# A change to a kernel

A Trainium2 kernel in raw Bass. Each change is traced through the code before it is run; then its result is given, and at the end why.

## The inputs

From the reference program:

~~~python
kernel_name = 'mk_xattn_ffn_d1_seqx_r8_1c924b'
~~~

The reference program's inputs, by name, type and shape:

~~~text
x: float32 [128, 64, 128]
ctx_1024: float32 [128, 64, 128]
L0_xattn_Wq: float32 [128, 8]
L0_xattn_bq: float32 [8]
L0_xattn_Wout: float32 [128, 128]
L0_xattn_bout: float32 [128]
L0_ffn_ln1_g: float32 [128]
L0_ffn_ln1_b: float32 [128]
L0_ffn_Wqkv: float32 [128, 384]
L0_ffn_bqkv: float32 [384]
L0_ffn_Wo: float32 [128, 128]
L0_ffn_bo: float32 [128]
L0_ffn_ln2_g: float32 [128]
L0_ffn_ln2_b: float32 [128]
L0_ffn_gate_w: float32 [128, 8]
L0_ffn_W1: float32 [8, 128, 512]
L0_ffn_b1: float32 [8, 512]
L0_ffn_W2: float32 [8, 512, 128]
L0_ffn_b2: float32 [8, 128]
L0_ffn_rW1: float32 [128, 512]
L0_ffn_rb1: float32 [512]
L0_ffn_rW2: float32 [512, 128]
L0_ffn_rb2: float32 [128]
L0_ffn_coef_w: float32 [128, 2]
L0_ffn_coef_b: float32 [2]
~~~

## The kernel

This version passes the check below. Parts that the changes do not touch are left out, as marked.

~~~python
from contextlib import ExitStack
import concourse.bass as bass
from concourse import mybir
F32 = mybir.dt.float32
BF16 = mybir.dt.bfloat16
I32 = mybir.dt.int32
U16 = mybir.dt.uint16
ALU = mybir.AluOpType
ACT = mybir.ActivationFunctionType
AX = mybir.AxisListType
P = 128
B, L, D = 128, 64, 128
NT = B * L // P
GT = 4
NG = NT // GT
GB = GT * P // L
IB = 4
DQ = 8
H, DH = 16, 8
E = 8
FF = 512
FC = FF // P
SLOTS = NT + E
K_TOP = 11
EPS = 1e-5
NEG = -3.0e38
# ... lines 27 to 34 stand in the diff
C_MK = C_MQ + 4
C_BA = C_MK + 2
NCOL = C_BA + 1
def groups(eng, step, first, last, lo, hi, n=2):
    assert lo % n == 0 and hi % n == 0
    for g in range(first, lo):
        step(g, g % n)
    with eng.Fori(0, (hi - lo) // n) as i:
        for k in range(n):
            step(i * n + (lo + k), k)
    for g in range(hi, last + 1):
        step(g, g % n)
def valid(g, n=NG):
    return not isinstance(g, int) or 0 <= g < n
def wait(eng, sem, count, most=NG):
    if isinstance(count, int):
        count = min(count, most)
        if count <= 0:
            return
    eng.wait_ge(sem, count)
def nth(g, par, most=NG, n=2):
# ... lines 56 to 60 left out
def build(nc, a, out):
    ctx = ExitStack()
    with ctx:
        def sb(name, shape, dt=F32, scope=ctx):
            return scope.enter_context(nc.sbuf_tensor(name, shape, dt))
        def sem(name):
            return ctx.enter_context(nc.semaphore(name))
        bank = [ctx.enter_context(nc.psum_tensor(f"bank{i}", [P, 512], F32)) for i in range(6)]
        pair = ctx.enter_context(nc.psum_tensor("pair", [P, 2, 512], F32))
        corr_dram = nc.dram_tensor("corr_dram", [L, 2 * L], F32, kind="Internal").ap()
        shift_dram = nc.dram_tensor("shift_dram", [1, 2 * L], F32, kind="Internal").ap()
        xs_dram = nc.dram_tensor("xs_dram", [SLOTS * P, XW], F32, kind="Internal").ap()
        xt_dram = nc.dram_tensor("xt_dram", [NG, P, GT * P], F32, kind="Internal").ap()
        cols = sb("cols", [P, NCOL])
        ident = sb("ident", [P, P])
        ones = sb("ones", [P, P])
        x3 = sb("x3", [P, NT, D])
        xh2 = sb("xh2", [P, NT, XW])
        logits = sb("logits", [P, NT, E + 2])
        coefb = sb("coefb", [P, 2])
        s_const = sem("s_const")
        x2_dram = nc.dram_tensor("x2_dram", [B * L, D], F32, kind="Internal").ap()
        K = dict(x2_dram=x2_dram, nc=nc, a=a, out=out, sb=sb, sem=sem, bank=bank, pair=pair, cols=cols, ident=ident,
                 ones=ones, x3=x3, xh2=xh2, xt_dram=xt_dram, logits=logits, coefb=coefb, s_const=s_const,
                 corr_dram=corr_dram, shift_dram=shift_dram, xs_dram=xs_dram)
        with ExitStack() as mid:
            vts = sb("vts", [P, NT, 2, 4], scope=mid)
# ... lines 88 to 94 stand in the diff
                gc=sb("gc", [P, E + 2], scope=mid),
# ... lines 96 to 103 stand in the diff
                s_c2=sem("s_c2"), s_xi=[sem(f"s_xi{i}") for i in range(2)])
            with ExitStack() as scope:
                correlate(K, scope, vts, m2, cvec, wo, vm)
            with ExitStack() as scope:
                attention(K, scope, vts, m2, cvec, wo, vm)
        with ExitStack() as scope:
            experts(K, scope)
def correlate(K, scope, vts, m2, cvec, wo, vm):
    nc, a, bank, cols, ident, ones = K["nc"], K["a"], K["bank"], K["cols"], K["ident"], K["ones"]
    s_const, s_c2, sem = K["s_const"], K["s_c2"], K["sem"]
    corr_dram, shift_dram = K["corr_dram"], K["shift_dram"]
    def sb(name, shape, dt=F32):
        return K["sb"](name, shape, dt, scope)
# ... lines 117 to 121 left out
    xin = sb("xin1", [P, IB, GT, D])
# ... lines 123 to 134 left out
    s_x, s_c = ([sem(f"{n}{i}") for i in range(IB)] for n in ("c_x", "c_c"))
    d_nh, d_bs, d_st, d_norm, d_wq = (sem(n) for n in ("c_nh", "c_bs", "c_st", "c_norm", "c_wq"))
    p_ve, p_rs = sem("c_ve"), sem("c_rs")
    t_c, t_x, t_mm = sem("c_tc"), sem("c_tx"), sem("c_mm")
    e_c, e_x, e_kq = sem("c_ec"), sem("c_ex"), sem("c_ekq")
    NCONST = 6
    s_constp = sem("s_constp")
    x_src = a["x"].rearrange("(t p) d -> p t d", p=P)
    c_src = a["ctx"].rearrange("(t p) d -> p t d", p=P)
    with nc.Block() as block:
        @block.sync
        def _(sp):
            sp.dma_start(ident[:], a["ident"]).then_inc(s_const, 16)
            sp.dma_start(wq8[:], a["wq8"]).then_inc(s_const, 16)
            def load(g, buf):
                wait(sp, t_c, g - IB + 1)
                sp.dma_start(cin[:, buf], c_src[:, bass.ds(g * GT, GT), :]).then_inc(s_c[buf], 16)
                wait(sp, d_norm, g - IB + 1)
                sp.dma_start(xin[:, buf], x_src[:, bass.ds(g * GT, GT), :]).then_inc(s_x[buf], 16)
# ... lines 154 to 160 stand in the diff
                sp.dma_start(K["xin"][:, g], x_src[:, bass.ds(g * GT, GT), :]).then_inc(K["s_xi"][g], 16)
        @block.gpsimd
        def _(pool):
            pool.dma_start(cols[:], a["cols"]).then_inc(s_constp, 16)
            pool.dma_start(sel[:], a["sel"]).then_inc(s_constp, 16)
            pool.dma_start(wout[:], a["wout_rev"]).then_inc(s_constp, 16)
            pool.dma_start(bo_bc[:], a["bo"].partition_broadcast(P)).then_inc(s_constp, 16)
            pool.dma_start(wo[:], a["wo"]).then_inc(s_constp, 16)
            pool.dma_start(K["coefb"][:], a["coef_b"].partition_broadcast(P)).then_inc(s_constp, 16)
            pool.wait_ge(d_nh, 1)
            def rstd(g, buf):
# ... lines 172 to 180 left out
        def _(dve):
# ... lines 182 to 190 left out
            def step(g, buf):
# ... lines 192 to 194 left out
                if valid(g + 1):
                    wait(dve, s_x[nxt], nth(g + 1, nxt, NG, IB), 16 * NG)
                    wait(dve, d_st, g)
                    for t in range(GT):
                        last = nc.vector.bn_stats(st6[:, o, t], xin[:, nxt, t])
# ... lines 200 to 206 left out
                if valid(g):
                    wait(dve, p_rs, g + 1)
                    wait(dve, t_x, g - 1)
                    for t in range(GT):
                        last = nc.vector.tensor_scalar(xn[:, par, t], xin[:, buf, t], mv[:, par, t, 0:1],
                                                       rs[:, par, t:t + 1], ALU.subtract, ALU.mult)
# ... lines 213 to 215 left out
        def _(act):
            act.wait_ge(s_constp, 16 * NCONST)
            def keep(blk4):
                for w in range(2):
                    last = nc.scalar.activation(kqT[:, w, bass.ds(blk4 * (P // 4), P)], bank[4 + w][:, 0:P],
                                                ACT.Identity, bias=cols[:, C_BA:C_BA + 1])
                last.then_inc(e_kq, 4)
            def step(g, buf):
# ... lines 224 to 227 left out
                wait(act, t_c, g + 1)
                nc.scalar.copy(cT[:, par], bank[par][:]).then_inc(e_c, 1)
                wait(act, t_x, g + 1)
                nc.scalar.copy(xT[:, par], bank[2 + par][:]).then_inc(e_x, 1)
# ... lines 232 to 235 left out
        def _(pe):
            pe.wait_ge(s_const, 32)
            pe.wait_ge(d_wq, 2)
            def step(g, buf):
                par = buf % 2
                if valid(g):
                    wait(pe, s_c[buf], nth(g, buf, NG, IB), 16 * NG)
                    wait(pe, e_c, g - 1)
                    for t in range(GT):
                        last = nc.tensor.transpose(bank[par][:, t * P:(t + 1) * P], cin[:, buf, t], ident[:])
                    last.then_inc(t_c, 1)
                if valid(g - 1):
# ... lines 248 to 253 left out
                    for w, src in enumerate((cT, xT)):
                        for t in range(GT):
                            last = nc.tensor.matmul(
                                bank[4 + w][t * 4 * DQ:(t + 1) * 4 * DQ, 0:P],
# ... lines 258 to 260 left out
                if valid(g):
                    wait(pe, d_norm, g + 1)
                    wait(pe, e_x, g - 1)
                    for t in range(GT):
                        last = nc.tensor.transpose(bank[2 + par][:, t * P:(t + 1) * P], xn[:, par, t], ident[:])
# ... lines 266 to 281 left out
    m_g, m_v, m_cor, m_m2, m_cv = (sem(n) for n in ("m_g", "m_v", "m_cor", "m_m2", "m_cv"))
    m_g2, m_bv, m_link, m_ex, m_w, m_z = (sem(n) for n in ("m_g2", "m_bv", "m_link", "m_ex", "m_w", "m_z"))
    m_gd, m_gl, m_wd, m_wl, m_vm = (sem(n) for n in ("m_gd", "m_gl", "m_wd", "m_wl", "m_vm"))
    with nc.Block() as block:
# ... lines 286 to 300 left out
        def _(pool):
            pool.memset(vm[:], 0.0).then_inc(m_vm, 1)
        @block.tensor
        def _(pe):
            n = 0
            for blk in range(4):
                for b in range(2):
                    last = nc.tensor.matmul(bank[2][0:L, 0:L], kT[:, blk, b * L:(b + 1) * L],
# ... lines 309 to 311 left out
            for i in range(2):
                for blk in range(4):
                    for b in range(2):
                        c = (blk * 2 + b) * L
                        last = nc.tensor.matmul(bank[3][i * L:(i + 1) * L, c:c + L], kT[:, blk, b * L:(b + 1) * L],
# ... lines 317 to 319 left out
            nc.tensor.matmul(bank[1][:, 0:D], bvb[:], wo[:], start=True, stop=True).then_inc(m_cv, 1)
            pe.wait_ge(m_gl, 16)
            nc.tensor.matmul(bank[0][:, 0:L], ones[0:L, :], gs[:], start=True, stop=True).then_inc(m_cor, 1)
            pe.wait_ge(m_wl, 32)
            nc.tensor.matmul(bank[0][:, P:2 * P], circ[:], wout[:], start=True, stop=True).then_inc(m_m2, 1)
# ... lines 325 to 329 left out
        def _(dve):
            nc.vector.memset(circ[:], 0.0).then_inc(m_z, 1)
            nc.vector.tensor_scalar(bvb[:], ones[:], cols[:, C_BV:C_BV + 1], None, ALU.mult).then_inc(m_bv, 1)
            dve.wait_ge(m_g, 1)
            nc.vector.tensor_copy(g2[:], bank[2][0:L, 0:L].unsqueeze(1).broadcast_to([L, 2, L])).then_inc(m_g2, 1)
            dve.wait_ge(m_v, 1)
            for blk in range(4):
                nc.vector.tensor_copy(
                    vts[:, 16 * blk:16 * blk + 16].rearrange("p t b r -> p b t r"),
                    bank[3][:, blk * P:(blk + 1) * P].rearrange("p (b t r) -> p b t r", b=2, t=16))
            dve.wait_ge(m_cv, 1)
# ... lines 341 to 350 stand in the diff
            for h2 in range(2):
                nc.vector.tensor_tensor(K["bqm"][:, 4 + h2:5 + h2], cols[:, C_BK:C_BK + 1],
                                        cols[:, C_MK + h2:C_MK + h2 + 1], ALU.mult)
            links = [0]
            def link(ins):
                links[0] += 1
                ins.then_inc(m_link, 1)
                dve.wait_ge(m_link, links[0])
            dve.wait_ge(m_cor, 1)
            link(nc.vector.tensor_scalar(cor[:], bank[0][:, 0:L], 1.0 / (B * DQ), None, ALU.mult))
# ... lines 361 to 364 left out
            link(nc.vector.tensor_scalar(nmax[:], top[:, 0:1], -1.0, None, ALU.mult))
            link(nc.vector.match_replace(c3[:], top[:, 8:16], c2[:], NEG))
            link(nc.vector.tensor_tensor(c2[:], c3[:], cor[:], ALU.is_lt))
            dve.wait_ge(m_ex, 1)
            link(nc.vector.tensor_tensor(wsh[:], ew[:], c2[:], ALU.mult))
            link(nc.vector.tensor_reduce(wsum[:, 0:1], wsh[:], AX.X, ALU.add))
            link(nc.vector.reciprocal(wsum[:, 1:2], wsum[:, 0:1]))
            nc.vector.tensor_scalar(wrow[:], wsh[:].unsqueeze(1).broadcast_to([P, 2, L]), wsum[:, 1:2], None,
                                    ALU.mult).then_inc(m_w, 1)
            dve.wait_ge(m_m2, 1)
            nc.vector.tensor_copy(m2[:], bank[0][:, P:2 * P])
def attention(K, scope, vts, m2, cvec, wo, vm):
    nc, a, bank, pair, cols, ident = K["nc"], K["a"], K["bank"], K["pair"], K["cols"], K["ident"]
# ... lines 378 to 385 stand in the diff
    vtx = sb("vtx", [P, 2, GT * P])
    xnT = sb("xnT", [P, 2, GT * P])
    qm = sb("qm", [P, 2, GB, 4, L])
    km = sb("km", [P, 2, GB, 2, L])
# ... lines 390 to 396 stand in the diff
    mT = sb("mT", [32, 2, P], BF16)
    st6 = sb("st6a", [P, GT, 6])
    mv = sb("mva", [P, 2, GT, 2])
    st6b = sb("st6b", [P, GT, 6])
    mvb = sb("mvb", [P, GT, 2])
    rsb = sb("rsb", [P, GT])
    veb = sb("veb", [P, GT])
    pw = sb("pw", [P, 5, GT])
    rs = sb("rs", [P, 2, GT])
    r2 = sb("r2", [P, 2, GT])
    nhalf = sb("nhalf", [P, GT])
    eps = sb("eps", [P, GT])
# ... lines 409 to 427 stand in the diff
    p_xb, p_c, p_b, p_rsb, p_r, p_x3, p_xh2 = (sem("p_" + n) for n in "xb c b rsb r x3 xh2".split())
    NZ = SLOTS // GT
    z_dst = K["xs_dram"].rearrange("(t p) d -> p t d", p=P)
    LO, HI = 4, NG - 2
    FIRST, LAST = -2, NG + 2
    x_src = a["x"].rearrange("(t p) d -> p t d", p=P)
    with nc.Block() as block:
        @block.sync
        def _(sp):
            def step(g, par):
                if valid(g + 3) and not (isinstance(g, int) and g < -1):
                    wait(sp, d_x2, g + 2)
                    sp.dma_start(xin[:, 1 - par], x_src[:, bass.ds((g + 3) * GT, GT), :]).then_inc(s_xi[1 - par], 16)
# ... lines 441 to 443 left out
                if valid(g - 2):
                    wait(sp, e_x2n, g - 1)
                    sp.dma_start(xt_dram[bass.ds(g - 2, 1)].rearrange("g p c -> p (g c)"),
                                 x2nT[:, par]).then_inc(s_xt[par], 16)
                if valid(g + 2, NZ):
                    sp.dma_start(z_dst[:, bass.ds((g + 2) * GT, GT), :], blank[:]).then_inc(s_z, 16)
            sp.dma_start(K["out"][B * L:, :].rearrange("(t p) d -> p t d", p=P), blank[:, :, 0:D]).then_inc(s_z, 16)
# ... lines 451 to 456 left out
        def _(pool):
            pool.wait_ge(d_c, 1)
            bout_bc = bout[:].unsqueeze(1).broadcast_to([P, GT, D])
            cvec_bc = cvec[:].unsqueeze(1).broadcast_to([P, GT, D])
            def step(g, par):
                o = 1 - par
                if valid(g + 2):
                    wait(pool, s_xi[par], nth(g + 2, par), 16 * NG)
                    pool.tensor_tensor(xin[:, par], xin[:, par], bout_bc, ALU.add).then_inc(p_xb, 1)
# ... lines 466 to 471 left out
                if valid(g + 2):
                    wait(pool, d_st, g + 3)
                    wait(pool, d_x1, g + 1)
                    wait(pool, e_xh, g + 1)
# ... lines 476 to 480 left out
                    pool.tensor_tensor(pw[:, 1], rs[:, par], rs[:, par], ALU.mult).then_inc(p_c, 1)
                    wait(pool, p_c, n + 3, 5 * NG)
                    pool.tensor_tensor(pw[:, 2], pw[:, 1], mv[:, par, :, 1], ALU.mult).then_inc(p_c, 1)
# ... lines 484 to 495 left out
        def _(act):
            def xpose_max(T, t):
                if valid(T + 2, NT):
                    q = t % 2
                    wait(act, t_m, T + 3, NT)
                    wait(act, t_st, T + 1, NT)
                    nc.scalar.copy(mT[:, q], mps[0:32, :]).then_inc(e_mt, 1)
            def step(g, par):
                o = 1 - par
                for t in range(GT):
                    T = g * GT + t
                    if valid(T + 1, NT):
                        q = (t + 1) % 2
                        wait(act, t_st, T + 2, NT)
                        wait(act, t_pv, T, NT)
                        nc.scalar.activation(pt[:, q].rearrange("p r b c -> p (r b c)"),
                                             pair[:].rearrange("p r c -> p (r c)"), ACT.Exp).then_inc(e_exp, 1)
                    if t == 0 and valid(g + 2):
                        wait(act, t_a, g + 1)
                        nc.scalar.copy(
                            vtx[:, par].rearrange("p (t l r) -> p t l r", l=16, r=4),
                            vts[:, bass.ds((g + 2) * GT, GT)].rearrange("p t b r -> p (t b) r").unsqueeze(2)
                            .broadcast_to([P, GB, 16, 4])).then_inc(e_vtx, 1)
                    if t == 1 and valid(g + 1):
                        wait(act, t_k, g + 2)
                        wait(act, t_st, g * GT, NT)
                        wait(act, d_qb, g)
                        for h2 in range(2):
                            last = nc.scalar.activation(
                                km[:, o, :, h2], g1[:].rearrange("p (b k) -> p b k", b=GB), ACT.Identity,
                                bias=bqm[:, 4 + h2:5 + h2], scale=cols[:, C_MK + h2:C_MK + h2 + 1])
                        last.then_inc(e_km, 1)
                    if t == 3 and valid(g - 2):
                        wait(act, t_b2, g - 1)
                        wait(act, t_l, g - 3)
                        wait(act, s_xt[par], nth(g - 4, par), 16 * NG)
# ... lines 532 to 541 stand in the diff
                        wait(act, t_st, g * GT, NT)
                        wait(act, d_qb, g)
                        for hp in range(4):
                            last = nc.scalar.activation(
                                qm[:, o, :, hp], g0[:].rearrange("p (b q) -> p b q", b=GB), ACT.Identity,
                                bias=bqm[:, hp:hp + 1], scale=cols[:, C_MQ + hp:C_MQ + hp + 1])
                        last.then_inc(e_qm, 1)
                    if t == 3 and valid(g + 2):
                        wait(act, p_r, g + 3)
                        wait(act, d_x1, g + 3)
                        wait(act, t_b, g + 1)
                        for i in range(GT):
                            last = nc.scalar.activation(xh[:, par, i], x1[:, par, i], ACT.Copy,
                                                        scale=r2[:, par, i:i + 1])
                        last.then_inc(e_xh, 1)
            groups(act, step, FIRST, LAST, LO, HI)
        @block.vector
        def _(dve):
# ... lines 560 to 562 left out
            def maxima(T, t):
                if valid(T + 2, NT):
                    q = t % 2
                    wait(dve, t_s, T + 3, NT)
                    for r in range(2):
                        last = nc.vector.tensor_reduce(mx[:, q, 8 * r:8 * r + 8],
                                                       sbank[r][:].rearrange("p (n k) -> p n k", k=L), AX.X, ALU.max)
                    last.then_inc(d_max, 1)
                    wait(dve, d_max, T + 3, NT)
                    wait(dve, t_m, T + 1, NT)
                    nc.vector.tensor_scalar(mhl[:, q, 0:16], mx[:, q], -1.0, None, ALU.mult).then_inc(d_mhi, 1)
                    wait(dve, d_mhi, T + 3, NT)
                    nc.vector.scalar_tensor_tensor(mhl[:, q, 16:32], mx[:, q], -1.0, mhl[:, q, 0:16],
                                                   ALU.mult, ALU.subtract).then_inc(d_mh, 1)
# ... lines 577 to 592 stand in the diff
                    T = g * GT + t
                    maxima(T, t)
                    if t == 0:
                        if valid(g + 1):
                            wait(dve, t_b, g + 2)
                            wait(dve, t_v, g)
                            nc.vector.tensor_scalar(xnT[:, o], g1[:], cols[:, C_G1:C_G1 + 1],
                                                    cols[:, C_B1:C_B1 + 1], ALU.mult, ALU.add).then_inc(d_xnT, 1)
                    if t == 1 and valid(g + 1):
                        wait(dve, e_qm, g + 2)
                        wait(dve, t_s, g * GT, NT)
                        nc.vector.tensor_copy(qmb[:, o].rearrange("p b h q -> p (b h q)"),
                                              qm[:, o].rearrange("p b h q -> p (b h q)"))
                        wait(dve, e_km, g + 2)
                        nc.vector.tensor_copy(kmb[:, o].rearrange("p b h k -> p (b h k)"),
                                              km[:, o].rearrange("p b h k -> p (b h k)")).then_inc(d_qb, 1)
                    if t == 2 and valid(g - 1):
                        wait(dve, t_o, g)
# ... lines 611 to 624 left out
                    if t == 3 and valid(g + 2):
                        wait(dve, p_c, (g + 2) * 5 + 2, 5 * NG)
                        wait(dve, e_xh, g + 1)
                        wait(dve, p_x3, g + 1)
                        for i in range(GT):
                            last = nc.vector.tensor_scalar(x1[:, par, i], x2[:, par, i], mv[:, par, i, 0:1],
                                                           rs[:, par, i:i + 1], ALU.subtract, ALU.mult)
                        last.then_inc(d_x1, 1)
                    normalise(g, T, t, par)
                    if t == 0 and valid(g - 3):
                        wait(dve, t_l, g - 2)
                        nc.vector.tensor_copy(logits[:, bass.ds((g - 3) * GT, GT), :],
                                              lps.rearrange("p (t e) -> p t e", t=GT)).then_inc(d_lg, 1)
# ... lines 638 to 651 stand in the diff
                        wait(dve, t_a, g + 3)
                        wait(dve, p_xb, g + 3)
                        wait(dve, d_x1, g + 1)
                        wait(dve, s_x2[par], nth(g, par), 16 * NG)
                        nc.vector.tensor_tensor(x2[:, par], g0[:].rearrange("p (t d) -> p t d", t=GT),
                                                xin[:, par], ALU.add).then_inc(d_x2, 1)
                        wait(dve, d_x2, g + 3)
                        for i in range(GT):
                            last = nc.vector.bn_stats(st6[:, i], x2[:, par, i])
                        last.then_inc(d_bs, 1)
                        wait(dve, d_bs, g + 3)
# ... lines 663 to 667 left out
                    if t == 3 and valid(g - 1):
# ... lines 669 to 671 left out
                        for i in range(GT):
                            last = nc.vector.tensor_scalar(xh2s[:, o, i], x3[:, (g - 1) * GT + i, :],
                                                           mvb[:, i, 0:1], rsb[:, i:i + 1], ALU.subtract, ALU.mult)
# ... lines 675 to 677 left out
        def _(pe):
            def scores_q(T, t, qpar):
                if valid(T + 2, NT):
                    wait(pe, d_max, T + 2, NT)
                    lb = (t + 2) % GT * 2
                    for b in range(2):
                        for hh in range(2):
                            for r in range(2):
                                rows = slice(r * L, (r + 1) * L)
                                c = (b * 2 + hh) * P
                                last = nc.tensor.matmul(
                                    sbank[r][:, c:c + P],
                                    qmb[rows, qpar, lb + b, 2 * hh:2 * hh + 2].rearrange("p h q -> p (h q)"),
                                    kmb[rows, qpar, lb + b].rearrange("p h k -> p (h k)"),
                                    start=True, stop=True)
                    last.then_inc(t_s, 1)
            def scores_k(T, t, kpar):
                if valid(T + 1, NT):
                    q = (t + 1) % 2
                    wait(pe, e_exp, T + 1, NT)
                    lb = (t + 1) % GT * 2
                    for b in range(2):
                        for r in range(2):
                            rows = slice(r * L, (r + 1) * L)
                            nc.tensor.matmul(
                                pair[:, r, b * 4 * L:(b + 1) * 4 * L],
                                km[rows, kpar, lb + b].rearrange("p h k -> p (h k)"),
                                qm[rows, kpar, lb + b].rearrange("p h q -> p (h q)"),
                                start=(b == 0), stop=False, skip_group_check=True)
                    wait(pe, e_mt, T + 2, NT)
                    for r in range(2):
                        for b in range(2):
                            for hh in range(2):
                                n = (r * 2 + b) * 2 + hh
                                c = (b * 2 + hh) * P
                                last = nc.tensor.matmul(pair[:, r, c:c + P], msel[:, n], mT[:, q],
                                                        start=False, stop=(b == 1 and hh == 1),
                                                        skip_group_check=True)
                    last.then_inc(t_st, 1)
            def weighted(g, T, t, par):
                if valid(T, NT):
                    q = t % 2
                    wait(pe, e_exp, T + 1, NT)
                    if t == 0:
                        wait(pe, d_vm, g + 1)
                    wait(pe, d_ctx, T, NT)
# ... lines 724 to 745 stand in the diff
                for t in range(GT):
                    T = g * GT + t
                    scores_k(T, t, par if t < 3 else o)
                    if t == 2 and valid(g + 1):
                        wait(pe, d_qb, g + 2)
                    scores_q(T, t, par if t < 2 else o)
                    if t == 0 and valid(g + 1):
                        wait(pe, e_xh, g + 2)
                        wait(pe, e_x2n, g - 2)
                        for i in range(GT):
                            last = nc.tensor.transpose(g1[:, i * P:(i + 1) * P], xh[:, o, i], ident[:])
                        last.then_inc(t_b, 1)
                    if t == 1 and valid(g + 1):
# ... lines 759 to 765 stand in the diff
                            last = nc.tensor.matmul(g1[:, i * P:(i + 1) * P], ctxT[:, o, i * P:(i + 1) * P], wo[:],
                                                    start=True, stop=True)
                        last.then_inc(t_o, 1)
                    if t == 3 and valid(g - 2):
                        wait(pe, d_xh2, g - 1)
                        wait(pe, d_x3, g)
                        wait(pe, d_lg, g - 2)
                        for i in range(GT):
                            last = nc.tensor.transpose(g1[:, i * P:(i + 1) * P], xh2s[:, par, i], ident[:])
                        last.then_inc(t_b2, 1)
                    weighted(g, T, t, par)
                    xpose_max(T, t)
                    if t == 0 and valid(g + 1):
                        wait(pe, d_xnT, g + 2)
                        wait(pe, d_x2, g + 2)
                        nc.tensor.matmul(g0[:], wqk[:, 0:D], xnT[:, o], start=True, stop=True).then_inc(t_q, 1)
                    if t == 0 and valid(g - 3):
                        wait(pe, e_x2n, g - 2)
                        wait(pe, d_xnT, g + 2)
                        for i in range(GT):
                            last = nc.tensor.matmul(lps[:, i * (E + 2):(i + 1) * (E + 2)],
                                                    x2nT[:, o, i * P:(i + 1) * P], gc[:], start=True, stop=True)
                        last.then_inc(t_l, 1)
                    if t == 1 and valid(g + 1):
                        wait(pe, e_qm, g + 2)
                        for i in range(GT):
                            last = nc.tensor.matmul(g0[:, i * P:(i + 1) * P], xnT[:, o, i * P:(i + 1) * P], wv[:],
                                                    start=True, stop=True)
                        last.then_inc(t_v, 1)
                    if t == 2 and valid(g + 2):
                        wait(pe, e_vtx, g + 3)
                        wait(pe, d_vm, g + 2)
                        for i in range(GT):
# ... lines 799 to 805 stand in the diff
    x3, xh2, xt_dram, logits, sem, xs_dram = K["x3"], K["xh2"], K["xt_dram"], K["logits"], K["sem"], K["xs_dram"]
    def sb(name, shape, dt=F32):
        return K["sb"](name, shape, dt, scope)
    w1 = sb("w1", [P, E, W1W])
    w2 = sb("w2", [P, E, FC * D])
    rw1 = sb("rw1", [P, FF])
    rw2 = sb("rw2", [P, FC, D])
    rb2 = sb("rb2", [P, D])
    c1 = sb("c1", [P, NT])
    c0g = sb("c0g", [P, NT])
# ... lines 816 to 850 left out
    rbank = [bank[2], bank[3]]
    rankb, totb = bank[4], bank[5]
    xbank = bank[3]
    s_r, s_w, s_sc, s_base = sem("s_r"), sem("s_w"), sem("s_sc"), sem("s_base")
    r_d, r_e, r_ec, r_oh, r_cum, r_rank, d_idx = (sem("r_" + n) for n in "d e ec oh cum rank idx".split())
    s_xr, s_xg, s_xs = ([sem(f"{n}{i}") for i in range(IB)] for n in "s_xr s_xg s_xs".split())
    s_acc = [sem(f"s_acc{i}") for i in range(YB)]
    f_l1, f_ge, f_l2, f_r, f_x3, f_a = (sem("f_" + n) for n in "l1 ge l2 r x3 a".split())
    x_tr, x_xt, x_meta, x_w1, x_l1, x_ge, x_l2, x_b2, x_y = (
        sem("x_" + n) for n in "tr xt meta w1 l1 ge l2 b2 y".split())
    NR, NSH, NW = 5, 3, 5
    s_sh = sem("s_sh")
    NU = SLOTS // 2
    out_v = out[0:B * L, :].rearrange("(t p) d -> p t d", p=P)
    x2_v = K["x2_dram"].rearrange("(t p) d -> p t d", p=P)
    xs_v = xs_dram.rearrange("(t p) d -> p t d", p=P)
    def per_tile(v):
        return v[:].unsqueeze(2).broadcast_to([P, NT, E])
    with nc.Block() as block:
        @block.sync
        def _(sp):
# ... lines 872 to 883 left out
            for dst, src in ((prio[:], a["prio"].partition_broadcast(P)), (triu[:].bitcast(U16), a["triu"]),
                             (oneb[:].bitcast(U16), a["oneb"]), (jrow[:], a["jrow"]), (token[:], a["token"])):
                sp.dma_start(dst, src).then_inc(s_r, 16)
            for g in range(1, IB):
                load(g, g)
            sp.dma_start(w1[:, :, FF + FC:], bass.AP(a["b2"].tensor, 0, [[0, P], [D, E], [1, D]])).then_inc(s_w, 16)
            for h in range(2):
                half = slice(h * E // 2, (h + 1) * E // 2)
# ... lines 892 to 921 left out
        def _(act):
# ... lines 923 to 927 left out
            def shared(g, par):
                for j in range(FC):
                    wait(act, f_l2, g - 1)
                    wait(act, f_l1, FC * g + j + 1, FC * NG)
                    nc.scalar.activation(hs[:, par, j], bank[j % 2][:], ACT.Gelu,
# ... lines 933 to 945 left out
        def _(dve):
# ... lines 947 to 953 left out
            link(nc.vector.tensor_tensor(cl[:], logits[:, :, E:E + 2],
                                         K["coefb"][:].unsqueeze(1).broadcast_to([P, NT, 2]), ALU.add))
            nc.vector.tensor_tensor(dif[:], lg, per_tile(r1), ALU.subtract)
            link(nc.vector.tensor_reduce(r2[:], cl[:], AX.X, ALU.max))
            nc.vector.tensor_tensor(cl[:], cl[:], r2[:].unsqueeze(2).broadcast_to([P, NT, 2]),
# ... lines 959 to 961 left out
            link(nc.vector.scalar_tensor_tensor(tmp[:], dif[:], 0.0,
                                                prio[:].unsqueeze(1).broadcast_to([P, NT, E]), ALU.is_ge, ALU.mult))
# ... lines 964 to 969 left out
            k, src, dst = 1, cum[0], cum[1]
            while k < NT:
                nc.vector.tensor_copy(dst[:, 1:k + 1], src[:, 1:k + 1])
                link(nc.vector.tensor_tensor(dst[:, k + 1:NT + 1], src[:, k + 1:NT + 1], src[:, 1:NT + 1 - k],
                                             ALU.add))
                k, src, dst = 2 * k, dst, src
# ... lines 976 to 979 left out
            nc.vector.reciprocal(gate[:], r1[:])
            link(nc.vector.reciprocal(r2[:], r2[:]))
            nc.vector.tensor_tensor(c1[:], ec[:, :, 1], r2[:], ALU.mult)
            link(nc.vector.tensor_tensor(c0g[:], ec[:, :, 0], r2[:], ALU.mult))
            nc.vector.tensor_tensor(xh2[:, :, D], c0g[:], gate[:], ALU.mult)
            link(nc.vector.tensor_copy(xh2[:, :, D + 1], token[:]))
            rb2_bc = rb2[:].unsqueeze(1).broadcast_to([P, GT, D])
            def shared(g, buf):
                rows = x3[:, bass.ds(g * GT, GT), :]
                wait(dve, s_xr[buf], nth(g, buf, NG, IB), 16 * NG)
                nc.vector.tensor_tensor(rows, rows, x2g[:, buf], ALU.add).then_inc(f_a, 1)
# ... lines 991 to 996 left out
                for i in range(GT):
                    T = g * GT + i
                    last = nc.vector.scalar_tensor_tensor(x3[:, T, :], tmp2[:, i], c1[:, bass.ds(T, 1)],
                                                          x3[:, T, :], ALU.mult, ALU.add)
# ... lines 1001 to 1015 left out
            link(nc.vector.tensor_scalar(small[:, i + 2], small[:, i + 1], float(P), None, ALU.mult))
            link(nc.vector.tensor_tensor(tmp[:], rankb[:].rearrange("p (t e) -> p t e", e=E),
                                         small[:, i + 2].unsqueeze(1).broadcast_to([P, NT, E]), ALU.add))
            link(nc.vector.tensor_tensor(tmp[:], tmp[:], oh[:], ALU.mult))
            link(nc.vector.tensor_reduce(r1[:], tmp[:], AX.X, ALU.add))
            nc.vector.tensor_copy(slot[:], r1[:]).then_inc(d_idx, 1)
            link(nc.vector.tensor_tensor(cmp[:], jrow[:].unsqueeze(2).broadcast_to([1, SLOTS, E]),
                                         end[0:1].unsqueeze(1).broadcast_to([1, SLOTS, E]), ALU.is_ge))
# ... lines 1024 to 1028 left out
            def spread(u, par):
                wait(dve, x_tr, u + 1, NU)
                wait(dve, x_l1, 2 * (u - 1), SLOTS)
                nc.vector.tensor_scalar(xsT[:, par], xbank[:, 0:2 * P], cols[:, C_G2:C_G2 + 1],
                                        cols[:, C_B2:C_B2 + 1], ALU.mult, ALU.add).then_inc(x_xt, 1)
# ... lines 1034 to 1046 left out
            def rows_out(v, par, k):
# ... lines 1048 to 1050 left out
                nc.vector.tensor_tensor(yb2[:, k], bank[4 + k][:, 0:D], w1b[:, i, FF + FC:], ALU.add).then_inc(x_b2, 1)
                wait(dve, x_b2, v + 1, SLOTS)
                nc.vector.tensor_scalar(ysb[:, i], yb2[:, k], weight[:, i:i + 1], None, ALU.mult).then_inc(x_y, 1)
# ... lines 1054 to 1070 left out
        def _(pe):
            pe.wait_ge(s_sh, 16 * NSH)
            def shared(g, buf):
                par = buf % 2
                if valid(g):
                    wait(pe, s_xg[buf], nth(g, buf, NG, IB), 16 * NG)
                    for j in range(FC):
                        wait(pe, f_ge, FC * g + j - 1, FC * NG)
                        nc.tensor.matmul(bank[j % 2][:], rw1[:, j * P:(j + 1) * P], xg[:, buf],
# ... lines 1080 to 1105 left out
            def turn(u, buf):
                wait(pe, s_xs[buf], nth(u, buf, NU, IB), 16 * NU)
                wait(pe, x_xt, u, NU)
                for k in range(2):
                    last = nc.tensor.transpose(xbank[:, k * P:(k + 1) * P], xsl[:, buf, k, 0:D], ident[:])
                last.then_inc(x_tr, 1)
            def layer2(v, k):
# ... lines 1113 to 1115 left out
                for j in range(FC):
                    last = nc.tensor.matmul(bank[4 + k][:, 0:D], hT[:, k, j], w2[:, e, j * D:(j + 1) * D],
# ... lines 1118 to 1141 left out
def layouts(i):
    import numpy as np
    f = np.float32
    heads = np.arange(P) // DH
    rev = (L - np.arange(L)) % L
    mq = np.stack([((heads % 8) // 2 == hp) / np.sqrt(DH) for hp in range(4)], 1).astype(f)
    mk = np.stack([heads % 2 == h2 for h2 in range(2)], 1).astype(f)
    wqkv, bqkv = i["L0_ffn_Wqkv"], i["L0_ffn_bqkv"]
    msel = np.zeros((32, 8, 2, L), np.uint16)
    for n in range(8):
        for h2 in range(2):
            msel[2 * n + h2, n, h2] = BF16_ONE
            msel[16 + 2 * n + h2, n, h2] = BF16_ONE
    sel = np.zeros((16, DQ, 2, 16, 4), f)
# ... lines 1156 to 1165 stand in the diff
    b1 = i["L0_ffn_b1"].reshape(E, FC, P).transpose(2, 0, 1)
    return {
        "x": i["x"].reshape(B * L, D),
        "ctx": i["ctx_1024"].reshape(B * L, D),
        "wq8": i["L0_xattn_Wq"],
        "wout_rev": np.concatenate([i["L0_xattn_Wout"][rev], i["L0_xattn_Wout"][L + rev]], 0),
        "bout": i["L0_xattn_bout"].reshape(1, D),
        "cols": np.concatenate([np.stack([i["L0_ffn_ln1_g"], i["L0_ffn_ln1_b"], i["L0_ffn_ln2_g"],
                                          i["L0_ffn_ln2_b"], bqkv[0:D], bqkv[D:2 * D], bqkv[2 * D:]], 1),
                                i["L0_ffn_rb1"].reshape(FC, P).T, mq, mk,
                                np.tile(i["L0_xattn_bq"], P // DQ)[:, None]], 1),
        "wqk": wqkv[:, 0:2 * D],
        "wv": wqkv[:, 2 * D:],
        "wo": i["L0_ffn_Wo"],
        "bo": i["L0_ffn_bo"].reshape(1, D),
        "gc": np.concatenate([i["L0_ffn_gate_w"], i["L0_ffn_coef_w"]], 1),
        "coef_b": i["L0_ffn_coef_b"].reshape(1, 2),
        "w1": np.concatenate([w1, b1], 2),
        "w2": i["L0_ffn_W2"].reshape(E, FC, P, D).transpose(2, 0, 1, 3).reshape(P, E, FC * D),
        "b2": i["L0_ffn_b2"].reshape(E, D),
        "rw1": i["L0_ffn_rW1"],
        "rw2": i["L0_ffn_rW2"].reshape(FC, P, D).transpose(1, 0, 2),
        "rb2": i["L0_ffn_rb2"].reshape(1, D),
        "ident": np.eye(P, dtype=f),
        "identb": np.diag(np.full(P, BF16_ONE, np.uint16)),
        "oneb": np.full((P, P), BF16_ONE, np.uint16),
# ... lines 1192 to 1199 stand in the diff
        "jrow": np.arange(SLOTS, dtype=f).reshape(1, SLOTS),
    }
def kernel(**inputs):
    import numpy as np
    import concourse.bacc as bacc
    from concourse.bass_utils import run_bass_kernel_spmd
    nc = bacc.Bacc("TRN2", target_bir_lowering=False, num_devices=1)
    arrays = {n: np.ascontiguousarray(v) for n, v in layouts({n: np.asarray(v) for n, v in inputs.items()}).items()}
    aps = {n: nc.dram_tensor(f"in_{n}", v.shape, mybir.dt.from_np(v.dtype), kind="ExternalInput").ap()
           for n, v in arrays.items()}
    out = nc.dram_tensor("out_0", (B * L + YB * P, D), F32, kind="ExternalOutput").ap()
    build(nc, aps, out)
    r = run_bass_kernel_spmd(nc, [{f"in_{n}": v for n, v in arrays.items()}], core_ids=[0])
    return r.results[0]["out_0"][:B * L].reshape(_OUT[0])
~~~

## The check

Each version is built for the chip and then run in the instruction-level simulator with its race detector on. The run must end, and the outputs must be finite and agree with the reference within bounds. A version can fail by a data race, a semaphore race, a deadlock, NaN or inf, wrong values, a read of memory that it has not written, or a refusal by the build. The simulator fills memory that was never written with NaN and refuses most reads of bytes that still belong to an earlier tile.

## Change 1, to the kernel above

~~~diff
--- before.py
+++ after.py
@@ -27,8 +27,7 @@
 BF16_ONE = 0x3F80
 W1W = FF + FC + D
 XW = D + 2
-VW = L + H // 2
-NC2 = 9
+NC2 = 7
 YB = 4
 C_G1, C_B1, C_G2, C_B2, C_BQ, C_BK, C_BV, C_RB1 = 0, 1, 2, 3, 4, 5, 6, 7
 C_MQ = C_RB1 + FC
@@ -88,7 +87,7 @@
             m2 = sb("m2", [P, D], scope=mid)
             cvec = sb("cvec", [P, D], scope=mid)
             wo = sb("wo", [P, D], scope=mid)
-            vm = sb("vm", [P, 2, GB, 2, 4, VW], scope=mid)
+            vm = sb("vm", [P, 2, GB, H // 2, 2, DH + 1], scope=mid)
             K.update(
                 wqk=sb("wqk", [P, 2 * D], scope=mid),
                 wv=sb("wv", [P, D], scope=mid),
@@ -96,8 +95,6 @@
                 bout=sb("bout", [P, D], scope=mid),
                 identb=sb("identb", [P, P], BF16, scope=mid),
                 msel=sb("msel", [32, 8, P], BF16, scope=mid),
-                dmask=sb("dmask", [P, 4, H // 2], scope=mid),
-                dspread=sb("dspread", [H // 2, L], scope=mid),
                 blank=sb("blank", [P, GT, XW], scope=mid),
                 bqm=sb("bqm", [P, 6], scope=mid),
                 xin=sb("xin", [P, 2, GT, D], scope=mid),
@@ -154,7 +151,7 @@
             groups(sp, load, 0, NG - 1, IB, NG, IB)
             for dst, name in ((K["wqk"][:], "wqk"), (K["wv"][:], "wv"), (K["gc"][:], "gc"),
                               (K["identb"][:].bitcast(U16), "identb"), (K["msel"][:].bitcast(U16), "msel"),
-                              (K["dmask"][:], "dmask"), (K["dspread"][:], "dspread"), (K["blank"][:], "blank")):
+                              (K["blank"][:], "blank")):
                 sp.dma_start(dst, a[name]).then_inc(K["s_c2"], 16)
             sp.dma_start(K["bout"][:], a["bout"].partition_broadcast(P)).then_inc(K["s_c2"], 16)
             for g in range(2):
@@ -341,10 +338,8 @@
             nc.vector.tensor_tensor(cvec[:], bank[1][:, 0:D], bo_bc[:], ALU.add)
             dve.wait_ge(s_c2, 16 * NC2)
             dve.wait_ge(m_vm, 1)
-            for i in range(2):
-                nc.vector.tensor_copy(
-                    vm[:, i, :, :, :, L:].rearrange("p b r h w -> p (b r) h w"),
-                    K["dmask"][:].unsqueeze(1).broadcast_to([P, 2 * GB, 4, H // 2]))
+            for h2 in range(2):
+                nc.vector.memset(vm[h2 * L:(h2 + 1) * L].rearrange("p i b n e w -> p (i b n) e w")[:, :, h2, DH:], 1.0)
             for hp in range(4):
                 nc.vector.tensor_tensor(K["bqm"][:, hp:hp + 1], cols[:, C_BQ:C_BQ + 1],
                                         cols[:, C_MQ + hp:C_MQ + hp + 1], ALU.mult)
@@ -378,8 +373,8 @@
     x3, xh2, xt_dram, logits, sem, s_const = K["x3"], K["xh2"], K["xt_dram"], K["logits"], K["sem"], K["s_const"]
     def sb(name, shape, dt=F32):
         return K["sb"](name, shape, dt, scope)
-    wqk, wv, gc, bout, identb, msel, dspread, blank, bqm, xin = (
-        K[n] for n in "wqk wv gc bout identb msel dspread blank bqm xin".split())
+    wqk, wv, gc, bout, identb, msel, blank, bqm, xin = (
+        K[n] for n in "wqk wv gc bout identb msel blank bqm xin".split())
     x2 = sb("x2", [P, 2, GT, D])
     x1 = sb("x1", [P, 2, GT, D])
     xh = sb("xh", [P, 2, GT, D])
@@ -390,7 +385,8 @@
     qmb = sb("qmb", [P, 2, GB, 4, L], BF16)
     kmb = sb("kmb", [P, 2, GB, 2, L], BF16)
     pt = sb("pt", [P, 2, 2, 2, 4 * L])
-    rd = sb("rd", [P, 2, P])
+    rd = sb("rd", [P, 2, H])
+    ctx = sb("ctx", [P, 2, D])
     ctxT = sb("ctxT", [P, 2, GT * P])
     mx = sb("mx", [P, 2, 16])
     mhl = sb("mhl", [P, 2, 32], BF16)
@@ -409,19 +405,19 @@
     idle = sb("idle", [P, 1])
     x2nT = sb("x2nT", [P, 2, GT * P])
     xh2s = sb("xh2s", [P, 2, GT, D])
-    dn = sb("dn", [H // 2, 2, 2 * P])
     g0, g1 = bank[0], bank[1]
     sbank = [bank[2], bank[3]]
-    cd = bank[4]
+    cd = bank[4][:, 0:H * (DH + 1)].rearrange("p (n w) -> p n w", w=DH + 1)
     mps = bank[5][:, 0:P // 2].bitcast(BF16)
+    cps = bank[5][:, P:2 * P]
     lps = g1[:, 0:GT * (E + 2)]
     s_xi, s_z = K["s_xi"], sem("s_z")
     s_xt, s_x2 = ([sem(f"{n}{i}") for i in range(2)] for n in ("s_xt", "s_x2"))
     x2_dst = K["x2_dram"].rearrange("(t p) d -> p t d", p=P)
     (t_a, t_b, t_q, t_k, t_v, t_o, t_b2, t_l) = (sem("t_" + n) for n in "a b q k v o b2 l".split())
-    t_s, t_m, t_st, t_pv, t_dn = (sem(n) for n in ("t_s", "t_m", "t_st", "t_pv", "t_dn"))
-    e_vtx, e_qm, e_km, e_xh, e_x2n, e_dn, e_exp, e_mt = (
-        sem("e_" + n) for n in "vtx qm km xh x2n dn exp mt".split())
+    t_s, t_m, t_st, t_pv, t_c = (sem(n) for n in ("t_s", "t_m", "t_st", "t_pv", "t_c"))
+    e_vtx, e_qm, e_km, e_xh, e_x2n, e_ctx, e_exp, e_mt = (
+        sem("e_" + n) for n in "vtx qm km xh x2n ctx exp mt".split())
     (d_c, d_max, d_mhi, d_mh, d_rd, d_ctx, d_xnT, d_qb, d_vm, d_x3, d_bsb, d_stb, d_xh2, d_x2, d_bs, d_st,
      d_x1, d_lg) = (sem("d_" + n) for n in
                     "c max mhi mh rd ctx xnT qb vm x3 bsb stb xh2 x2 bs st x1 lg".split())
@@ -532,10 +528,12 @@
                         nc.scalar.activation(x2nT[:, par], g1[:], ACT.Identity,
                                              bias=cols[:, C_B2:C_B2 + 1],
                                              scale=cols[:, C_G2:C_G2 + 1]).then_inc(e_x2n, 1)
-                    if valid(T, NT):
-                        wait(act, t_pv, T + 1, NT)
-                        wait(act, t_dn, T - 1, NT)
-                        nc.scalar.copy(dn[:, t % 2], cd[L:VW, 0:2 * P]).then_inc(e_dn, 1)
+                    if valid(T - 1, NT):
+                        wait(act, t_c, T, NT)
+                        if t == 1:
+                            wait(act, t_o, g - 1)
+                        pg, pt_ = (par, t - 1) if t else (o, GT - 1)
+                        nc.scalar.copy(ctxT[:, pg, pt_ * P:(pt_ + 1) * P], cps).then_inc(e_ctx, 1)
                     xpose_max(T, t)
                     if t == 0 and valid(g + 1):
                         wait(act, t_q, g + 2)
@@ -577,16 +575,13 @@
             def normalise(g, T, t, par):
                 if valid(T, NT):
                     q = t % 2
-                    wait(dve, t_dn, T + 1, NT)
-                    nc.vector.reciprocal(rd[:, q], cd[:, 2 * P:3 * P]).then_inc(d_rd, 1)
+                    wait(dve, t_pv, T + 1, NT)
+                    nc.vector.reciprocal(rd[:, q], cd[:, :, DH]).then_inc(d_rd, 1)
                     wait(dve, d_rd, T + 1, NT)
-                    if t == 0:
-                        wait(dve, t_o, g - 1)
-                    for r in range(2):
-                        rows = slice(r * L, (r + 1) * L)
-                        last = nc.vector.tensor_tensor(ctxT[rows, par, t * P:(t + 1) * P],
-                                                       cd[0:L, r * P:(r + 1) * P], rd[rows, q], ALU.mult)
-                    last.then_inc(d_ctx, 1)
+                    wait(dve, t_c, T - 1, NT)
+                    nc.vector.tensor_tensor(ctx[:, q].rearrange("p (n d) -> p n d", d=DH), cd[:, :, 0:DH],
+                                            rd[:, q].unsqueeze(2).broadcast_to([P, H, DH]),
+                                            ALU.mult).then_inc(d_ctx, 1)
             def step(g, par):
                 o = 1 - par
                 for t in range(GT):
@@ -638,14 +633,12 @@
                     if t == 1 and valid(g + 1):
                         wait(dve, t_v, g + 2)
                         wait(dve, t_pv, g * GT, NT)
-                        apart = (VW + 2 * DH) // DH
                         for h2 in range(2):
                             for b2 in range(2):
-                                dst = vm[h2 * L:(h2 + 1) * L, o].rearrange(
-                                    "p (t b) r h (s d) -> p b t r (h s) d", b=2, d=DH)[:, b2]
                                 last = nc.vector.tensor_copy(
-                                    dst[:, :, :, h2:h2 + 3 * apart + 1:apart],
-                                    g0[b2 * L:(b2 + 1) * L].rearrange("p (t r h e d) -> p e t r h d", t=GT, r=2, e=2,
+                                    vm[h2 * L:(h2 + 1) * L, o].rearrange("p (t b) n e w -> p b e t n w",
+                                                                         b=2)[:, b2, h2, :, :, 0:DH],
+                                    g0[b2 * L:(b2 + 1) * L].rearrange("p (t n e d) -> p e t n d", t=GT, e=2,
                                                                       d=DH)[:, h2])
                         last.then_inc(d_vm, 1)
                     if t == 2 and valid(g + 2):
@@ -724,22 +717,22 @@
                     for r in range(2):
                         for b in range(2):
                             for hp in range(4):
+                                n = 4 * r + hp
                                 last = nc.tensor.matmul(
-                                    cd[0:VW, (r * 2 + b) * L:(r * 2 + b + 1) * L], vm[:, par, t * 2 + b, r, hp],
-                                    pt[:, q, r, b, hp * L:(hp + 1) * L], start=(hp == 0), stop=(hp == 3))
+                                    cd[b * L:(b + 1) * L, 2 * n:2 * n + 2], pt[:, q, r, b, hp * L:(hp + 1) * L],
+                                    vm[:, par, t * 2 + b, n], start=True, stop=True)
                     last.then_inc(t_pv, 1)
-            def spread_den(T, t):
+            def xpose_ctx(T, t):
                 if valid(T, NT):
-                    wait(pe, e_dn, T + 1, NT)
-                    for r in range(2):
-                        last = nc.tensor.matmul(cd[r * L:(r + 1) * L, 2 * P:3 * P], dspread[:],
-                                                dn[:, t % 2, r * P:(r + 1) * P], start=True, stop=True)
-                    last.then_inc(t_dn, 1)
+                    wait(pe, d_ctx, T + 1, NT)
+                    wait(pe, e_mt, T + 3, NT)
+                    nc.tensor.transpose(cps, ctx[:, t % 2], ident[:]).then_inc(t_c, 1)
             def xpose_max(T, t):
                 if valid(T + 2, NT):
                     q = t % 2
                     wait(pe, d_mh, T + 3, NT)
                     wait(pe, e_mt, T + 2, NT)
+                    wait(pe, e_ctx, T, NT)
                     nc.tensor.transpose(mps[0:32, :], mhl[:, q], identb[:]).then_inc(t_m, 1)
             def step(g, par):
                 o = 1 - par
@@ -759,7 +752,7 @@
                         wait(pe, d_lg, g - 2)
                         nc.tensor.matmul(g1[:], wqk[:, D:2 * D], xnT[:, o], start=True, stop=True).then_inc(t_k, 1)
                     if t == 2 and valid(g - 1):
-                        wait(pe, d_ctx, g * GT, NT)
+                        wait(pe, e_ctx, g * GT, NT)
                         wait(pe, e_km, g + 2)
                         wait(pe, d_lg, g - 2)
                         for i in range(GT):
@@ -799,7 +792,7 @@
                             last = nc.tensor.matmul(g0[:, i * P:(i + 1) * P], vtx[:, par, i * P:(i + 1) * P], m2[:],
                                                     start=True, stop=True)
                         last.then_inc(t_a, 1)
-                    spread_den(T, t)
+                    xpose_ctx(T, t)
             groups(pe, step, FIRST, LAST, LO, HI)
 def experts(K, scope):
     nc, a, out, bank, pair, cols, ident = (K[n] for n in "nc a out bank pair cols ident".split())
@@ -1156,10 +1149,6 @@
     for r in range(4):
         for p in range(2):
             sel[np.arange(16), 2 * r + p, p, np.arange(16), r] = 1
-    dmask = np.zeros((2, L, 4, 4, 2), f)
-    for hp in range(4):
-        for h2 in range(2):
-            dmask[h2, :, hp, hp, h2] = 1
     blank = np.zeros((P, GT, XW), f)
     blank[:, :, D + 1] = B * L + np.arange(YB)[None, :] * P + np.arange(P)[:, None]
     w1 = i["L0_ffn_W1"].transpose(1, 0, 2)
@@ -1192,8 +1181,6 @@
         "triu": np.triu(np.full((P, P), BF16_ONE, np.uint16), 1),
         "sel": sel.reshape(4, 4, DQ, 2, L).transpose(1, 0, 2, 3, 4).reshape(P, 2, L),
         "msel": msel.reshape(32, 8, P),
-        "dmask": dmask.reshape(P, 4, H // 2),
-        "dspread": np.repeat(np.eye(H // 2, dtype=f), DH, 1),
         "prio": np.arange(E, 0, -1, dtype=f).reshape(1, E),
         "blank": blank,
         "token": (np.arange(NT)[None, :] * P + np.arange(P)[:, None]).astype(f),
~~~

### Trace

1. The hunks, in order.
- `VW` goes; `NC2` 9 → 7.
- `vm` becomes `[P, 2, GB, 8, 2, 17]`.
- `dmask` and `dspread` lose their tiles, two `s_c2` DMAs and layouts.
- `correlate`, DVE: the `dmask` copies become two memsets of 1.0 on `vm`.
- `rd` becomes `[P, 2, 16]`; `ctx` is new; `dn` goes.
- `cd` is a `[P, 16, 17]` view of bank 4; `cps = bank[5][:, P:2 * P]` shares bank 5 with `mps`; `t_dn`/`e_dn` become `t_c`/`e_ctx`.
- ACT copies `cps` into `ctxT`.
- DVE `normalise` writes `ctx`; the V copy into `vm` is re-laid.
- PE `weighted` swaps operands; `xpose_ctx` replaces `spread_den`; `xpose_max` gains an `e_ctx` wait; the `t_o` matmuls wait on `e_ctx`.

2. `s_c2` count. The loop now loads wqk, wv, gc, identb, msel, blank (6), plus `bout`: 7. `16 * NC2` = 112 matches; the old count was 8 + 1 = 9.

3. The memsets. `pool.memset(vm[:], 0.0).then_inc(m_vm, 1)` precedes `dve.wait_ge(m_vm, 1)`. Memset h2 writes partitions `h2*64..`, `e = h2`, column 16. The two cover different partitions, starting at 0 and 64. `(i b n)` merges adjacent dims: 2·8·8 = 128. The V copies write columns `0:DH` only, so the ones survive.

4. The arithmetic. In `scores_k`, `pair[:, r, b*256..]` has partitions (h2, k) and columns (hp, q). With `mq` = `(heads % 8)//2 == hp`, `mk` = `heads % 2 == h2` and rows `r*64..`, the head is 8r + 2hp + h2 = 2n + h2 for `n = 4 * r + hp`. The matmul uses `pt[..., hp*L:(hp+1)*L]` as lhsT (K = 128, M = 64 queries) and `vm[:, par, 2t+b, n]` (2 × 17 = 34 columns). Partition half h2 is nonzero only at `e = h2`, so output slot 2n + e holds head 2n + e, with its denominator in column 16. The V source `(t n e d)` spans 4·8·2·16 = 512, `[:, h2]` picks head 2n + h2, and batch `(t b)` = 2t + b2 matches. The destination has free dims t, n, w = 4, 8, 16, like the source. `ctx` is tokens × (head, d); its transpose is features × tokens, the `ctxT` layout that `wo` contracts over.

5. Operand legality. `cd` uses 272 fp32 columns, inside one 512-column bank. Outputs start at partition 0 or 64 with K = 128, so they are column tiles of one row tile. Every matmul has `start=True, stop=True`; the Trainium skill, "PSUM — Partial Sum Buffer", states that such a flag clears bits and not data, so earlier slots remain readable. The `tensor_tensor` has one PSUM input (`cd`) and one SBUF input (`rd`). The fp32 transpose writes 128 columns at bytes 512–1023 of bank 5; `mps` holds bytes 0–255.

6. Bank 4. PE tile T waits `d_ctx ≥ T`, so DVE has finished both reads of tile T−1 (the multiply waited on `d_rd`). DVE waits `t_pv ≥ T + 1`, set by the last of 16 matmuls, which complete in program order. ACT no longer reads this bank.

7. Bank 5, the new sharing. The same page warns that two engines on one bank and quadrant collide even at different columns. Let XM(T) write `mps` and raise `t_m` to T+3, XC(T) write `cps` and raise `t_c` to T+1. PE order: XM(T), XC(T), XM(T+1). ACT order at T: CC(T−1), which raises `e_ctx` to T, then MC(T), which raises `e_mt` to T+3.
- CC(T−1) against XC(T−1): `wait(act, t_c, T)`.
- CC(T−1) against XM(T): the new `wait(pe, e_ctx, T, NT)`.
- MC(T) against XM(T): `t_m ≥ T+3`. MC(T) against XC(T): `wait(pe, e_mt, T + 3, NT)`.
- MC(T−1) against XM(T): `e_mt ≥ T+2`.
- XC(T) overwriting `cps` before CC(T−1) has read: XM(T), earlier on PE, already waited `e_ctx ≥ T`.
Trips: T = −2, −1: XM waits `e_ctx` ≤ 0, skipped, and no XC exists. T = 0: XC(0) waits `e_mt ≥ 3`. T = 30: XM waits `e_ctx ≥ 30`, XC waits `e_mt ≥ 33`. Both chains hold.

8. The tail, NT = 64. XM(T) exists only while T+2 < 64, so the last is XM(61), which waits `e_ctx ≥ 61`. Does anything else hold XC(62) and XC(63) behind CC(61) and CC(62)?
- XC(62), g = 15, t = 2: its own waits are `d_ctx ≥ 63` and `e_mt ≥ min(65, 64) = 64`. The value 64 comes from MC(61), issued in ACT's T = 61 step, after CC(60) but before CC(61). The t == 2 wait is `e_ctx ≥ g*GT = 60`. `weighted(62)` waits `e_exp ≥ 63`, the exp of tile 62, also issued in step T = 61. `scores_k(62)` waits `e_exp ≥ 63` and `e_mt ≥ 64`. None reaches CC(61).
- Through DVE: `d_ctx ≥ 63` depends on `t_pv`, `d_rd` and `t_c ≥ 61`. The DVE waits on ACT semaphores (`e_qm`, `e_km`, `e_xh`) sit under `valid(g + 1)` and `valid(g + 2)`, false at g = 15. Lines 611–624 are left out; they follow `wait(dve, t_o, g)` = 15, which carries only `e_ctx ≥ 61`, waited for by XM(61) earlier on PE.
- ACT step T = 62 waits `t_st ≥ 64` and `t_pv ≥ 62`, runs the exp of tile 63, and only then issues CC(61). PE meanwhile has exp 62 in hand, runs `weighted(62)`, and after `d_ctx ≥ 63` writes `cps` with tile 62.
So the write XC(62) and the read CC(61) of the same `cps` bytes have no semaphore between them.
- XC(63): `weighted(63)` waits `e_exp ≥ 64`, the exp that precedes CC(61). At t == 3, `d_xh2`, `d_x3` and `d_lg` are DVE semaphores. `e_mt` is already 64. CC(62), in ACT step T = 63, is likewise unordered against XC(63).

9. The remaining buffers. `ctx[:, q]`: DVE waits `t_c ≥ T−1`, which is XC(T−2), the last reader of slot q; XC(T) waits `d_ctx ≥ T+1`. `rd[:, q]` of tile T−2 was read by a multiply covered via `t_pv` → `d_ctx`. `ctxT[:, par, 0:P]` is first rewritten at t == 1 after `t_o ≥ g−1`, the group g−2 reader. The t = 0 copy writes slot `o`, column block 3, after step g−1's wait. The `t_o` matmuls wait `e_ctx ≥ 4g`, all four tiles of group g−1; at g = 16 that is 64, raised by CC(63) at T = 64.

10. Deadlock? XM(T) needs CC(T−1), which follows exp(T+1), which needs `t_st ≥ T+2` (issued earlier in PE step T) and `t_pv ≥ T`. ACT's t == 1 wait `t_k` and t == 3 wait `t_b2` are raised before `xpose_max` in the same PE step. `t_o ≥ g−1` came in step g−1. XC(T) needs MC(T), which needs only XM(T) and `t_st ≥ T+1`. No cycle forms.

11. Weighing. Counts, layout, legality and progress hold, and bank 5 is ordered through tile 61 by the wait inside `xpose_max`. That wait sits under `valid(T + 2, NT)` and vanishes for tiles 62 and 63, where `xpose_ctx` has no `e_ctx` wait of its own. The missing order exists on every schedule, whether or not ACT happens to win. The forecast is a data race on `cps` in bank 5, between PE's transpose of tile 62 and ACT's copy of tile 61.

Verdict before the run: it fails with a data race (chance of passing: 8 in 100).

### Result

The version failed with a data race.

~~~text
PsumBankConflict: PSUM bank conflict (core 0): PE WRITE(bank5) and the earlier Activation READ(bank5) both use PSUM bank 5, partitions 0-31, and nothing orders them: the earlier instruction is Activation instruction #420 and engine PE is only synchronized with Activation instructions through #418.
Prior Instruction I-1806 : ACT TensorCopy wait:S[t_c]>=62 out=[dt.float32@ctxT_set+640:[[1024, 128], [1, 128]]] in=[dt.float32@bank5_set+128:[[512, 128], [1, 128]]]  update:S[e_ctx]++1
Current Instruction I-4709 :  PE Matmult wait:S[e_mt]>=64 out=[dt.float32@bank5_set+128:[[512, 128], [1, 128]]] in=[dt.float32@ident_set:[[128, 128], [1, 128]], dt.float32@ctx_set:[[256, 128], [1, 128]]] start_tensor_calc=True stop_tensor_calc=True is_transpose=True tile_size=(128, 128) tile_position=(0, 0)  update:S[t_c]++1
~~~

## Trying a fix

Step 8 found this. `out` at `ctxT_set+640` and `t_c>=62` mark ACT's copy of tile 61; `e_mt>=64` and `ctx_set` slot 0 mark PE's transpose of tile 62. `xpose_ctx` needs its own `e_ctx` wait, which also covers tile 63.

~~~diff
--- before.py
+++ after.py
@@ -727,4 +727,5 @@
                     wait(pe, d_ctx, T + 1, NT)
                     wait(pe, e_mt, T + 3, NT)
+                    wait(pe, e_ctx, T, NT)
                     nc.tensor.transpose(cps, ctx[:, t % 2], ident[:]).then_inc(t_c, 1)
             def xpose_max(T, t):
~~~

Tiles 62 and 63 now wait for `e_ctx` counts 62 and 63, raised by the copies of tiles 61 and 62. Those copies need only earlier transposes and scores that PE issues earlier in the same step, so no cycle appears. Through tile 61 the wait repeats what `xpose_max` already gave. The remaining risk is a later fault in the tail or wrong values, unlikely by the traced counts and layout. Chance of passing: 92 in 100.

The patched version passed the check.

The run confirms that the added wait lets the check pass, though the patched version was not run on a chip. It cures the fault: tiles 62 and 63 gain a real order and lose only the forbidden overlap. Lifting the wait out of `valid(T + 2, NT)` in `xpose_max` would also do. The forecast's "need only" is false: in step 63, ACT reaches the copy only after `wait(act, s_xt[par], nth(g - 4, par), 16 * NG)`, a wait for a DMA.

## Why change 1 failed

The rule is in the Trainium skill, "PSUM — Partial Sum Buffer": two engines must not access one bank and quadrant unordered, and the hardware does not arbitrate. Before the change, `cps` did not exist and ACT did not read bank 5 for `ctxT`, which DVE wrote from bank 4.

On a chip, an overlap raises `PSUM_COLLISION`, and a late copy would put tile 62's data in tile 61's `ctxT` block (not run).

The trace in hindsight. Step 8 decided it, by following the guard `valid(T + 2, NT)` past its last tile. Step 7's item on overwriting `cps` rests on `xpose_max` and so holds only through tile 61, the limit that step 8 supplies. Step 8's DVE path rested in part on left-out lines; the message settles that doubt, since it reports that nothing orders the two instructions. The second gap it named, tile 63's transpose against tile 62's copy, was not reported; the patched version closes it too, as the added wait demands `e_ctx >= 63` there. Steps 1, 3, 4 and 5 give false numbers, because they take `DH` as 16 where the code sets `H, DH = 16, 8`. The last dimension of `vm` and `cd` is 9, not 17, and the denominator sits in column 8, not 16. Each `weighted` matmul writes 18 columns, not 34. The V source spans 4·8·2·8 = 512, and its destination dims are 4, 8, 8. `cd` uses 144 columns, not 272. The head mapping, the fit in one bank and the race in bank 5 do not depend on these numbers.

To carry over. In a software-pipelined loop, when a buffer's reuse is protected by a wait inside a different stage, check that stage's `valid(...)` guard against the range of the stage it protects. Run the last tiles by hand, where the look-ahead stage no longer executes.
